# Start-up and chunk-boundary rescheduling in the decoder-layer kernel: split first feature load, TensorE warm-up matmuls, and reordered ScalarE and VectorE work

A Trainium2 kernel in raw Bass, reviewed for correctness before it was run.

## The reference

~~~python
import numpy as np
import jax
import jax.numpy as jnp
def _softmax(x, axis=-1):
    return jax.nn.softmax(x, axis=axis)
def _gelu(x):
    return jax.nn.gelu(x, approximate=True)
def _silu(x):
    return jax.nn.silu(x)
def _sigmoid(x):
    return jax.nn.sigmoid(x)
def _layernorm(x, axis=-1, eps=1e-05):
    m = jnp.mean(x, axis=axis, keepdims=True)
    v = jnp.var(x, axis=axis, keepdims=True)
    return (x - m) / jnp.sqrt(v + eps)
def _scatter_add(tgt, idx, src, axis=0):
    return tgt.at[idx].add(src)
def _segment_sum(src, seg, n):
    return jax.ops.segment_sum(src, seg, n)
kernel_name = 'mk_decoder_postln_d1_seqx_r4_56c701'
def setup_inputs(seed: int=0):
    np.random.seed(seed)
    _w = jnp.asarray
    def _rec_inputs():
        import jax
        import jax.numpy as jnp
        _rk = jax.random.key(seed)
        x = -0.0005207 + 1.001 * jax.random.normal(jax.random.fold_in(_rk, 1), (1, 2048, 256), jnp.float32)
        _lenS = 2048 - jax.random.randint(jax.random.fold_in(_rk, 7), (1,), 0, max(1, 2048 // 4) + 1, jnp.int32)
        _lenS2 = 1601 - jax.random.randint(jax.random.fold_in(_rk, 8), (1,), 0, max(1, 1601 // 4) + 1, jnp.int32)
        _ctx_1024P = jax.random.normal(jax.random.fold_in(_rk, 11), (1, 16, 256), jnp.float32)
        _ctx_1024c = jax.random.dirichlet(jax.random.fold_in(_rk, 511), 0.3 * jnp.ones((16,), jnp.float32), (1, 1601))
        _ctx_1024t = jnp.einsum('bsk,bkd->bsd', _ctx_1024c, _ctx_1024P)
        _ctx_1024t = _ctx_1024t * jax.lax.rsqrt(jnp.mean(jnp.square(_ctx_1024t)) + 1e-12) * 0.953939
        ctx_1024 = -5.72187e-05 + 0.999849 * (_ctx_1024t + 0.3 * jax.random.normal(jax.random.fold_in(_rk, 611), (1, 1601, 256), jnp.float32))
        return (x, ctx_1024)
    x, ctx_1024 = _rec_inputs()
    def _L0_attn_setup():
        import jax, jax.numpy as jnp
        import numpy as np
        B, S, D, K = (4, 1024, 256, 64)
        key = jax.random.key(seed)
        kx, kq, kk, kv, ko = jax.random.split(key, 5)
        scale = 1.0 / np.sqrt(D)
        return {'x': jax.random.normal(kx, (B, S, D), dtype=jnp.float32), 'Wq': jax.random.uniform(kq, (K, D), dtype=jnp.float32, minval=-scale, maxval=scale), 'Wk': jax.random.uniform(kk, (K, D), dtype=jnp.float32, minval=-scale, maxval=scale), 'Wv': jax.random.uniform(kv, (K, D), dtype=jnp.float32, minval=-scale, maxval=scale), 'Wo': jax.random.uniform(ko, (D, K), dtype=jnp.float32, minval=-1.0 / np.sqrt(K), maxval=1.0 / np.sqrt(K))}
    _L0_attn_all = _L0_attn_setup()
    _L0_attn_in = {k: v for k, v in _L0_attn_all.items() if k in ('Wq', 'Wk', 'Wv', 'Wo')}
    del _L0_attn_all
    def _L0_xattn_setup():
        import jax, jax.numpy as jnp
        import numpy as np
        key = jax.random.key(seed)
        ks = jax.random.split(key, 5)
        b, n_q, n_kv = (16, 128, 1024)
        query_dim, context_dim, heads, dim_head = (256, 256, 16, 64)
        inner = heads * dim_head
        x = jax.random.normal(ks[0], (b, n_q, query_dim), dtype=jnp.float32)
        context = jax.random.normal(ks[1], (b, n_kv, context_dim), dtype=jnp.float32)
        Wq = jax.random.normal(ks[2], (query_dim, inner), dtype=jnp.float32) * query_dim ** (-0.5)
        Wkv = jax.random.normal(ks[3], (context_dim, 2 * inner), dtype=jnp.float32) * context_dim ** (-0.5)
        Wout = jax.random.normal(ks[4], (inner, query_dim), dtype=jnp.float32) * inner ** (-0.5)
        bout = jnp.zeros((query_dim,), dtype=jnp.float32)
        return {'x': x, 'context': context, 'Wq': Wq, 'Wkv': Wkv, 'Wout': Wout, 'bout': bout}
    _L0_xattn_all = _L0_xattn_setup()
    _L0_xattn_in = {k: v for k, v in _L0_xattn_all.items() if k in ('Wq', 'Wkv', 'Wout', 'bout')}
    del _L0_xattn_all
    def _L0_ffn_setup():
        import jax, jax.numpy as jnp
        import numpy as np
        D_IN, D_HID = (256, 1024)
        def _ternary(key, shape):
            return jax.random.randint(key, shape, -1, 2).astype(jnp.float32)
        def _tlin(x, w, s):
            return jnp.einsum('bsi,oi->bso', x, w) * s
        key = jax.random.key(seed)
        ks = jax.random.split(key, 12)
        inv = lambda fan: 1.0 / np.sqrt(fan).astype(np.float32)
        return {'x': jax.random.normal(ks[0], (4, 512, D_IN), dtype=jnp.float32), 'w1_w': _ternary(ks[1], (D_HID, D_IN)), 'w1_s': jax.random.uniform(ks[2], (D_HID,), dtype=jnp.float32) * inv(D_IN), 'w2_w': _ternary(ks[3], (D_HID, D_IN)), 'w2_s': jax.random.uniform(ks[4], (D_HID,), dtype=jnp.float32) * inv(D_IN), 'h1_w': _ternary(ks[5], (D_HID, D_HID)), 'h1_s': jax.random.uniform(ks[6], (D_HID,), dtype=jnp.float32) * inv(D_HID), 'h2_w': _ternary(ks[7], (D_HID, D_HID)), 'h2_s': jax.random.uniform(ks[8], (D_HID,), dtype=jnp.float32) * inv(D_HID), 'w3_w': _ternary(ks[9], (D_IN, D_HID)), 'w3_s': jax.random.uniform(ks[10], (D_IN,), dtype=jnp.float32) * inv(D_HID)}
    _L0_ffn_all = _L0_ffn_setup()
    _L0_ffn_in = {k: v for k, v in _L0_ffn_all.items() if k in ('w1_w', 'w1_s', 'w2_w', 'w2_s', 'h1_w', 'h1_s', 'h2_w', 'h2_s', 'w3_w', 'w3_s')}
    del _L0_ffn_all
    return {'x': x, 'ctx_1024': ctx_1024, 'L0_attn_Wq': _L0_attn_in['Wq'], 'L0_attn_Wk': _L0_attn_in['Wk'], 'L0_attn_Wv': _L0_attn_in['Wv'], 'L0_attn_Wo': _L0_attn_in['Wo'], 'L0_xattn_Wq': _L0_xattn_in['Wq'], 'L0_xattn_Wkv': _L0_xattn_in['Wkv'], 'L0_xattn_Wout': _L0_xattn_in['Wout'], 'L0_xattn_bout': _L0_xattn_in['bout'], 'L0_ffn_w1_w': _L0_ffn_in['w1_w'], 'L0_ffn_w1_s': _L0_ffn_in['w1_s'], 'L0_ffn_w2_w': _L0_ffn_in['w2_w'], 'L0_ffn_w2_s': _L0_ffn_in['w2_s'], 'L0_ffn_h1_w': _L0_ffn_in['h1_w'], 'L0_ffn_h1_s': _L0_ffn_in['h1_s'], 'L0_ffn_h2_w': _L0_ffn_in['h2_w'], 'L0_ffn_h2_s': _L0_ffn_in['h2_s'], 'L0_ffn_w3_w': _L0_ffn_in['w3_w'], 'L0_ffn_w3_s': _L0_ffn_in['w3_s']}
def reference(x, ctx_1024, L0_attn_Wq, L0_attn_Wk, L0_attn_Wv, L0_attn_Wo, L0_xattn_Wq, L0_xattn_Wkv, L0_xattn_Wout, L0_xattn_bout, L0_ffn_w1_w, L0_ffn_w1_s, L0_ffn_w2_w, L0_ffn_w2_s, L0_ffn_h1_w, L0_ffn_h1_s, L0_ffn_h2_w, L0_ffn_h2_s, L0_ffn_w3_w, L0_ffn_w3_s):
    import jax
    import jax.numpy as jnp
    def _L0_attn_ref(x, Wq, Wk, Wv, Wo):
        import jax, jax.numpy as jnp
        import numpy as np
        B, S, D, K = (4, 1024, 256, 64)
        Q = jax.nn.elu(x @ Wq.T) + 1.0
        Kf = jax.nn.elu(x @ Wk.T) + 1.0
        V = x @ Wv.T
        KV_sum = jnp.cumsum(Kf[..., :, None] * V[..., None, :], axis=1)
        K_sum = jnp.cumsum(Kf, axis=1)
        num = jnp.einsum('bsk,bskm->bsm', Q, KV_sum)
        den = jnp.einsum('bsk,bsk->bs', Q, K_sum)[..., None]
        out = num / (den + 1e-06)
        return out @ Wo.T
    def _L0_xattn_ref(x, context, Wq, Wkv, Wout, bout):
        import jax, jax.numpy as jnp
        import numpy as np
        heads, dim_head = (16, 64)
        b, n_q, _ = x.shape
        n_kv = context.shape[1]
        scale = dim_head ** (-0.5)
        q = x @ Wq
        kv = context @ Wkv
        k, v = jnp.split(kv, 2, axis=-1)
        def split_heads(t):
            bb, n, _ = t.shape
            return t.reshape(bb, n, heads, dim_head).transpose(0, 2, 1, 3)
        q, k, v = map(split_heads, (q, k, v))
        i_idx = jnp.arange(n_q)[:, None]
        j_idx = jnp.arange(n_kv)[None, :]
        mask = j_idx % n_q == i_idx
        sim = jnp.einsum('bhid,bhjd->bhij', q, k) * scale
        max_neg = -jnp.finfo(sim.dtype).max
        sim = jnp.where(mask[None, None, :, :], sim, max_neg)
        attn = jax.nn.softmax(sim, axis=-1)
        out = jnp.einsum('bhij,bhjd->bhid', attn, v)
        out = out.transpose(0, 2, 1, 3).reshape(b, n_q, heads * dim_head)
        return out @ Wout + bout
    def _L0_ffn_ref(x, w1_w, w1_s, w2_w, w2_s, h1_w, h1_s, h2_w, h2_s, w3_w, w3_s):
        import jax, jax.numpy as jnp
        import numpy as np
        D_IN, D_HID = (256, 1024)
        def _ternary(key, shape):
            return jax.random.randint(key, shape, -1, 2).astype(jnp.float32)
        def _tlin(x, w, s):
            return jnp.einsum('bsi,oi->bso', x, w) * s
        h = jax.nn.silu(_tlin(x, w1_w, w1_s)) * _tlin(x, w2_w, w2_s)
        h = jax.nn.gelu(_tlin(h, h1_w, h1_s), approximate=False)
        h = jax.nn.gelu(_tlin(h, h2_w, h2_s), approximate=False)
        return _tlin(h, w3_w, w3_s)
    x = _layernorm(x + _L0_attn_ref(x, L0_attn_Wq, L0_attn_Wk, L0_attn_Wv, L0_attn_Wo), axis=-1)
    x = _layernorm(x + _L0_xattn_ref(x, ctx_1024, L0_xattn_Wq, L0_xattn_Wkv, L0_xattn_Wout, L0_xattn_bout), axis=-1)
    x = _layernorm(x + _L0_ffn_ref(x, L0_ffn_w1_w, L0_ffn_w1_s, L0_ffn_w2_w, L0_ffn_w2_s, L0_ffn_h1_w, L0_ffn_h1_s, L0_ffn_h2_w, L0_ffn_h2_s, L0_ffn_w3_w, L0_ffn_w3_s), axis=-1)
    return x
_drawn_inputs = setup_inputs
def setup_inputs(seed=0):
    import zlib
    import numpy as np
    out = dict(_drawn_inputs(seed))
    spreads = {'L0_xattn_bout': (0.0, 0.1)}
    factors = {'L0_attn_Wq': 8.0,
     'L0_attn_Wk': 8.0,
     'L0_attn_Wv': 3.565,
     'L0_attn_Wo': 3.83,
     'L0_ffn_w1_w': 8.0,
     'L0_ffn_w1_s': 8.0,
     'L0_ffn_w2_w': 8.0,
     'L0_ffn_w2_s': 8.0,
     'L0_ffn_h1_w': 8.0,
     'L0_ffn_h1_s': 8.0,
     'L0_ffn_h2_w': 8.0,
     'L0_ffn_h2_s': 8.0,
     'L0_ffn_w3_w': 8.0,
     'L0_ffn_w3_s': 8.0}
    for name, (base, spread) in spreads.items():
        noise = np.random.default_rng([zlib.crc32(name.encode()), seed]).standard_normal(out[name].shape)
        drawn = base * np.exp(spread * noise) if base else spread * noise
        out[name] = jnp.asarray(drawn.astype(out[name].dtype))
    for name, factor in factors.items():
        out[name] = (out[name] * factor).astype(out[name].dtype)
    return out
~~~

## The kernel before

This version passed the check below.

Parts that the change does not touch are left out, as marked.

~~~python
from contextlib import ExitStack
import concourse.bass as bass
from concourse import mybir
ALU = mybir.AluOpType
ACT = mybir.ActivationFunctionType
AX = mybir.AxisListType
F32 = mybir.dt.float32
F32R = mybir.dt.float32r
I32 = mybir.dt.int32
P = 128
S = 2048
SC = 1601
D = 256
DK = D // P
KH = 64
INNER = 1024
IK = INNER // P
F = 1024
FK = F // P
T = 512
CHUNKS = S // T
MEAN_TILE = -(-SC // P)
TT = T // P
LAST_CTX = MEAN_TILE + 1 - (CHUNKS - 1) * TT
LAST_KEYS = SC - (CHUNKS - 1) * T
assert 0 < LAST_CTX <= TT
EPS = 1e-5
DEN_EPS = 1e-6
W1, W2, H1, H2, W3 = 0, DK * F, 2 * DK * F, 2 * DK * F + FK * F, 2 * DK * F + 2 * FK * F
WCOLS = W3 + FK * D
EARLY = 2 * CHUNKS
ECOLS = H2 // EARLY
LATE = 10
LCOLS = (WCOLS - H2) // LATE
assert ECOLS * EARLY == H2 and LCOLS * LATE == WCOLS - H2
PIECES = EARLY + LATE
PAIRS = 3
GATE_SLOTS = FK
HID_SLOTS = FK // 2
OUT_SLOTS = TT // 2
SLOTS = GATE_SLOTS + 2 * HID_SLOTS + OUT_SLOTS
TILES = 3 * FK
HF = 3
LAST_PARTS = [(0, 2), (2, 3), (3, 4)]
STORES = CHUNKS - 1 + len(LAST_PARTS)
LO_PIECES = GATE_SLOTS + 2 * HID_SLOTS * 4 + OUT_SLOTS * 4
assert SLOTS % PAIRS == 0 and TILES % HF == 0 and LCOLS == F
def decoder_layer(nc, x_tok, x_feat, ctx_feat, wqkv_d, wo_d, wv_d, wout_d, bout_d, ffn_w, scales_d, w3s_d, out):
    with ExitStack() as ctx:
        def sem(name):
            return ctx.enter_context(nc.semaphore(name))
        def keep(name, shape, dt=F32):
            return ctx.enter_context(nc.sbuf_tensor(name, shape, dt))
        W = keep("W", [P, WCOLS], F32R)
        x2_all = keep("x2_all", [P, CHUNKS, TT * D])
        x2T_all = keep("x2T_all", [P, DK, S])
        scales = keep("scales", [P, 4 * FK])
        w3s = keep("w3s", [P, D])
        stats = keep("stats", [P, TT, 6])
        mv = [keep(f"mv{i}", [P, TT, 2]) for i in range(3)]
        rstd = [keep(f"rstd{i}", [P, TT]) for i in range(3)]
        shift = [keep(f"shift{i}", [P, TT]) for i in range(2)]
        eps = keep("eps", [P, TT])
        zero = keep("zero", [P, TT])
# ... lines 65 to 69 left out
        def area(stack):
            return lambda name, shape, dt=F32: stack.enter_context(nc.sbuf_tensor(name, shape, dt))
        with ExitStack() as attention:
            with ExitStack() as low:
# ... lines 74 to 76 left out
                ctx_chunk = sb("ctx_chunk", [P, DK, T])
                xT = sb("xT", [P, DK, T])
                e_k = sb("e_k", [P, TT, KH])
                r_k = sb("r_k", [P, TT, KH])
# ... lines 81 to 87 left out
                kv1 = sb("kv1", [P, TT, 2 * KH + 1])
                sT = sb("sT", [P, TT, P])
                state = sb("state", [KH, TT + 1, KH + 1])
                numT = sb("numT", [KH + 1, T])
                den = sb("den", [P, TT])
                rden = sb("rden", [P, TT])
# ... lines 94 to 121 left out
        ps = ctx.enter_context(nc.psum_tensor("ps", [P, 8, 512], F32))
        QK, KV, SC_B, ND_B, Y_B, U_B = 0, 1, 2, 3, 4, 6
        kv_ps = ps[:, KV, :].rearrange("p (t c) -> p t c", t=TT)
        s_ps = ps[:, SC_B, :].rearrange("p (t c) -> p t c", t=TT)
        y_ps = ps[:, Y_B:Y_B + 2, :].rearrange("p b (t c) -> p (b t) c", t=2)
        u_ps = ps[:, U_B:U_B + 2, :].rearrange("p b (t c) -> p (b t) c", t=2)
        delta_ps = ps[0:KH, ND_B, 0:TT * (KH + 1)].rearrange("p (t c) -> p t c", t=TT)
        numT_ps = ps[0:KH + 1, ND_B, :]
        den_ps = [ps[:, bank, 0:TT] for bank in (QK, ND_B)]
        wvo_ps = [ps[:, U_B + c, 0:D] for c in range(DK)]
        x2T_ps = [ps[:, U_B + c, :] for c in range(DK)]
        flag_ps = ps[0:1, U_B, 0:1]
        got_xT, got_xt, got_wqkv, got_wo = sem("got_xT"), sem("got_xt"), sem("got_wqkv"), sem("got_wo")
        got_wv, got_wout, got_ctx, got_bout = sem("got_wv"), sem("got_wout"), sem("got_ctx"), sem("got_bout")
        got_scales, got_w3s = sem("got_scales"), sem("got_w3s")
        got_stage = [sem("got_stage0"), sem("got_stage1")]
        got_late = [sem("got_late0"), sem("got_late1")]
        got_again, stored = sem("got_again"), sem("stored")
        ident_zero, ident_made = sem("ident_zero"), sem("ident_made")
        mask_one, mask_made = sem("mask_one"), sem("mask_made")
        dve_consts = sem("dve_consts")
        wvo_done, qkv_done, sd_done, u_done = sem("wvo_done"), sem("qkv_done"), sem("sd_done"), sem("u_done")
        num_done, den_done, y_done, tr_done, flag_sum = sem("num_done"), sem("den_done"), sem("y_done"), sem("tr_done"), sem("flag_sum")
        wvo_copied, qkv_acted, u_copied = sem("wvo_copied"), sem("qkv_acted"), sem("u_copied")
        num_copied, x2T_copied, w_rounded = sem("num_copied"), sem("x2T_copied"), sem("w_rounded")
        x2_kept = sem("x2_kept")
        x1_made, x2_made, ctx_summed = sem("x1_made"), sem("x2_made"), sem("ctx_summed")
        mean_step, tail_filled = sem("mean_step"), sem("tail_filled")
        sT_made, state_step, elu_made = sem("sT_made"), sem("state_step"), sem("elu_made")
        den_step, res1_made, res2_made = sem("den_step"), sem("res1_made"), sem("res2_made")
        stats_made = [sem(f"stats{i}_made") for i in (1, 2, 3)]
        mv_made = [sem(f"mv{i}_made") for i in (1, 2, 3)]
        w_looked, weights_looked, flag_made = sem("w_looked"), sem("weights_looked"), sem("flag_made")
        ub_made = sem("ub_made")
        pool_consts, pool_step = sem("pool_consts"), sem("pool_step")
        norm_ready = [sem(f"norm{i}_ready") for i in (1, 2, 3)]
        slot_done = sem("slot_done")
        xs_hi_made, xs_ready = sem("xs_hi_made"), sem("xs_ready")
        silu_made, gate_made = sem("silu_made"), sem("gate_made")
        gelu_made = sem("gelu_made")
        hi_made, h_ready = sem("hi_made"), sem("h_ready")
        out_read = sem("out_read")
        tile_done, tile_read = sem("tile_done"), sem("tile_read")
        out_added, out_made = sem("out_added"), sem("out_made")
        lo_made, lo_used = sem("lo_made"), sem("lo_used")
        block = ctx.enter_context(nc.Block())
        @block.sync
        def _(sp):
            sp.dma_start(xT[:, :, :], x_feat[0]).then_inc(got_xT, 16)
            sp.dma_start(wv[:, :, :], wv_d).then_inc(got_wv, 16)
            sp.dma_start(wout[:, :, :], wout_d).then_inc(got_wout, 16)
            def load_piece(n, i):
                sp.dma_start(stage[i][:, :], ffn_w[:, bass.ds((2 * n + i) * ECOLS, ECOLS)]).then_inc(got_stage[i], 16)
            def load_xT(n):
                sp.wait_ge(qkv_done, n)
                sp.dma_start(xT[:, :, :], x_feat[bass.ds(n, 1)].rearrange("a p k t -> (a p) k t")).then_inc(got_xT, 16)
            def load_ctx(n, cols=T):
                sp.wait_ge(u_done, n)
                sp.wait_ge(ctx_summed, n)
                sp.dma_start(ctx_chunk[:, :, 0:cols], ctx_feat[:, :, bass.ds(n * T, cols)]).then_inc(got_ctx, 16)
            def keep_x2(n):
                sp.wait_ge(x2_made, n + 1)
                sp.dma_start(x2_all[:, bass.ds(n, 1), :].rearrange("p a c -> p (a c)"),
                             x2[:, :, :].rearrange("p t d -> p (t d)")).then_inc(x2_kept, 16)
            def chunk(n, ctx_cols=T, xT_left=True, first=False, last=False):
                if xT_left:
                    load_xT(n + 2)
# ... lines 189 to 201 left out
            load_piece(0, 1)
            chunk(0, first=True)
            with sp.Fori(1, CHUNKS - 2) as n:
                chunk(n)
            chunk(CHUNKS - 2, ctx_cols=LAST_KEYS, xT_left=False)
            chunk(CHUNKS - 1, xT_left=False, last=True)
            sp.wait_ge(res1_made, CHUNKS)
            for i in range(LATE):
# ... lines 210 to 259 left out
        def _(pool):
# ... lines 261 to 272 left out
            def factors(which, n, done, c0=0, c1=TT):
# ... lines 274 to 280 left out
                nc.gpsimd.tensor_tensor(rstd[which][:, cols], rstd[which][:, cols], minus_half[:, cols],
                                        ALU.pow).then_inc(norm_ready[which] if last else pool_step, 1)
                if not last:
                    pool.wait_ge(pool_step, done + 2)
# ... lines 285 to 311 left out
        def _(act):
# ... lines 313 to 319 left out
            act.dma_start(xt[:, :, :], x_tok[0]).then_inc(got_xt, 16)
            def qkv_parts(m, first=False):
                act.wait_ge(qkv_done, m + 1)
                nc.scalar.activation(e_qk[:, :], ps[:, QK, :], ACT.Exp)
                nc.scalar.activation(r_qk[:, :], ps[:, QK, :], ACT.Relu)
                nc.scalar.activation(e_k[:, :, :], kv_ps[:, :, 0:KH], ACT.Exp)
                nc.scalar.activation(r_k[:, :, :], kv_ps[:, :, 0:KH], ACT.Relu)
                if not first:
                    act.wait_ge(num_done, m)
                nc.scalar.copy(kv1[:, :, KH:2 * KH], kv_ps[:, :, KH:2 * KH]).then_inc(qkv_acted, 1)
            def round_piece(n, i):
                act.wait_ge(got_stage[i], 16 * (n + 1))
                nc.scalar.copy(W[:, bass.ds((2 * n + i) * ECOLS, ECOLS)], stage[i][:, :]).then_inc(w_rounded, 1)
            def round_late(i):
                act.wait_ge(got_late[i % 2], 16 * (i // 2 + 1))
                c = H2 + i * LCOLS
                nc.scalar.copy(W[:, c:c + LCOLS], late_stage[i % 2][:, :]).then_inc(w_rounded, 1)
            def first_norm(n):
                act.wait_ge(norm_ready[0], n + 1)
# ... lines 339 to 341 left out
                a.then_inc(x1_made, 1)
            def second_norm(n, first=False):
                act.wait_ge(tr_done, n + 1)
                if not first:
# ... lines 346 to 350 left out
                a.then_inc(x2_made, 1)
            def sum_ctx(n, keys=T, first=False):
                act.wait_ge(got_ctx, 16 * (n + 1))
                if not first:
                    act.wait_ge(ctx_summed, n)
                for k in range(DK):
                    a = nc.scalar.activation(ctx_again[:, k, 0:keys], ctx_chunk[:, k, 0:keys], ACT.Copy,
                                             accum_out=ctx_sums[:, k, bass.ds(n, 1)])
                a.then_inc(ctx_summed, 1)
            def keep_x2T(n):
                act.wait_ge(tr_done, n + 2)
                for k in range(DK):
                    c = nc.scalar.copy(x2T_all[:, k, bass.ds(n * T, T)], x2T_ps[k])
                c.then_inc(x2T_copied, 1)
            def chunk(n, step):
                last = step == CHUNKS - 1
                sum_ctx(n, LAST_KEYS if last else T, first=step == 0)
                if step >= 2:
                    second_norm(n - 2, first=step == 2)
                act.wait_ge(elu_made, n + 1)
                if not last:
                    qkv_parts(n + 1)
                else:
                    act.wait_ge(x2T_copied, 3)
                    split_x_hi(0)
                act.wait_ge(num_done, n + 1)
                nc.scalar.copy(numT[:, :], numT_ps).then_inc(num_copied, 1)
                if step >= 1:
                    first_norm(n - 1)
                if not last:
                    round_piece(n, 0)
                act.wait_ge(u_done, n + 1)
                if step >= 1:
                    act.wait_ge(res2_made, n)
                if not last:
                    nc.scalar.copy(ub[:, :, :], u_ps).then_inc(u_copied, 1)
                    round_piece(n, 1)
                else:
                    nc.scalar.copy(ub[:, 0:LAST_CTX, :], u_ps[:, 0:LAST_CTX, :])
                    mean_u = u_ps[:, LAST_CTX - 1, :].unsqueeze(1).to_broadcast([P, TT - LAST_CTX, D])
                    nc.scalar.copy(ub[:, LAST_CTX:TT, :], mean_u).then_inc(u_copied, 1)
                if step >= 2 and not last:
                    keep_x2T(n - 2)
            def split_x_hi(n):
                nc.scalar.copy(xs[0][:, :, :], x2T_all[:, :, bass.ds(n * T, T)]).then_inc(xs_hi_made, 1)
            qkv_parts(0, first=True)
            act.wait_ge(wvo_done, 1)
            for c in range(DK):
                cp = nc.scalar.copy(wvo[:, c, :], wvo_ps[c])
            cp.then_inc(wvo_copied, 1)
            chunk(0, 0)
# ... lines 402 to 405 left out
            def hi(n, tile):
                h = h1 if tile // FK != 1 else h2
                nc.scalar.copy(h[0][:, tile % FK, :], hf[tile % HF][:, :]).then_inc(hi_made, 1)
            def ffn(n, base=0, first=False, last=False):
                for m in range(GATE_SLOTS + 1):
                    if m < GATE_SLOTS:
                        act.wait_ge(slot_done, SLOTS * n + m + 1)
                        if m >= HF:
                            act.wait_ge(h_ready, TILES * n + m - HF + 1)
                        nc.scalar.activation(hf[m % HF][:, :], ps[:, 2 * (m % PAIRS), :], ACT.Silu,
                                             scale=scales[:, m:m + 1]).then_inc(silu_made, 1)
                    if m:
# ... lines 418 to 421 left out
                    if first and m == GATE_SLOTS:
                        keep_x2T(CHUNKS - 3)
                        round_piece(CHUNKS - 1, 1)
                        second_norm(CHUNKS - 2)
                        first_norm(CHUNKS - 1)
                for layer in range(2):
                    if layer == 1 and not last:
                        act.wait_ge(slot_done, SLOTS * n + GATE_SLOTS)
                        split_x_hi(n + 1 - base)
                    for j in range(HID_SLOTS):
                        slot = GATE_SLOTS + layer * HID_SLOTS + j
                        act.wait_ge(slot_done, SLOTS * n + slot + 1)
                        for b in range(2):
                            tile = FK * (layer + 1) + 2 * j + b
                            act.wait_ge(h_ready, TILES * n + tile - HF + 1)
                            s = FK * (layer + 2) + 2 * j + b
                            nc.scalar.activation(hf[tile % HF][:, :], ps[:, 2 * (slot % PAIRS) + b, :], ACT.Gelu,
                                                 scale=scales[:, s:s + 1]).then_inc(gelu_made, 1)
                        if first and layer == 0 and j == 0:
                            act.wait_ge(res2_made, CHUNKS)
                        if first and layer == 0 and j == HID_SLOTS - 1:
                            act.wait_ge(x2_kept, 16 * CHUNKS)
                        for b in range(2):
                            tile = FK * (layer + 1) + 2 * j + b
                            act.wait_ge(gelu_made, 2 * FK * n + tile - FK + 1)
                            hi(n, tile)
                        if first and layer == 0:
                            round_late(2 * j)
                            round_late(2 * j + 1)
                            if j == 0:
                                keep_x2T(CHUNKS - 2)
                            if j == 1:
                                second_norm(CHUNKS - 1)
                            if j == 2:
                                keep_x2T(CHUNKS - 1)
                        if first and layer == 1 and j < 2:
                            round_late(2 * HID_SLOTS + j)
            act.wait_ge(got_scales, 16)
            ffn(0, first=True)
            with act.Fori(1, CHUNKS - 1) as n:
                ffn(n)
            ffn(CHUNKS - 1, last=True)
            act.wait_ge(flag_made, 1)
            finer = act.value_load(flag[0:1, 0:1], min_val=0, max_val=1)
            with act.If(finer > 0):
                split_x_hi(0)
                with act.Fori(CHUNKS, 2 * CHUNKS - 1) as n:
                    ffn(n, base=CHUNKS)
                ffn(2 * CHUNKS - 1, base=CHUNKS, last=True)
        @block.vector
        def _(dve):
            nc.vector.memset(den_pick[0:KH, :], 0.0)
            nc.vector.memset(den_pick[KH:KH + 1, :], 1.0)
            nc.vector.memset(ones[:, :], 1.0)
            nc.vector.memset(kv1[:, :, 2 * KH:2 * KH + 1], 1.0).then_inc(dve_consts, 1)
            def elu(m):
                dve.wait_ge(qkv_acted, m + 1)
                nc.vector.scalar_tensor_tensor(qT[:, :], e_qk[0:KH, :], 1.0, r_qk[0:KH, :], ALU.min, ALU.add)
                nc.vector.scalar_tensor_tensor(kT[:, :], e_qk[KH:P, :], 1.0, r_qk[KH:P, :], ALU.min, ALU.add)
                nc.vector.scalar_tensor_tensor(kv1[:, :, 0:KH], e_k[:, :, :], 1.0, r_k[:, :, :],
                                               ALU.min, ALU.add).then_inc(elu_made, 1)
            def look(g, source, c, cols):
                dve.wait_ge(w_rounded, g + 1)
                nc.vector.scalar_tensor_tensor(source[:, :], source[:, :], 1.0, W[:, bass.ds(c, cols)].bitcast(F32),
                                               ALU.mult, ALU.not_equal,
                                               accum_out=unequal[:, bass.ds(g, 1)]).then_inc(w_looked, 1)
            def look_early(n, i):
                look(2 * n + i, stage[i], (2 * n + i) * ECOLS, ECOLS)
            def look_late(i):
                look(EARLY + i, late_stage[i % 2], H2 + i * LCOLS, LCOLS)
            def moments(which, n, src, tiles=range(TT)):
                for t in tiles:
                    s = nc.vector.bn_stats(stats[:, t, :], src[:, t, :])
                s.then_inc(stats_made[which], 1)
                dve.wait_ge(dve_consts, 1)
                dve.wait_ge(stats_made[which], n + 1)
                for t in tiles:
                    s = nc.vector.bn_aggr(mv[which][:, t, :], stats[:, t, :])
                s.then_inc(mv_made[which], 1)
            def scores(n, first=False):
                dve.wait_ge(sd_done, n + 1)
                nc.vector.tensor_tensor(sT[:, :, :], s_ps, mask[:, :, :], ALU.mult).then_inc(sT_made, 1)
                if not first:
                    dve.wait_ge(state_step, (TT + 1) * n)
                    nc.vector.tensor_copy(state[:, 0, :], state[:, TT, :]).then_inc(state_step, 1)
                else:
                    nc.vector.memset(state[:, 0, :], 0.0).then_inc(state_step, 1)
                for t in range(TT):
# ... lines 510 to 512 left out
            def fill_mean():
# ... lines 514 to 522 left out
                s.then_inc(tail_filled, 1)
            def second_residual(n, first=False):
                dve.wait_ge(x1_made, n + 1)
                dve.wait_ge(ub_made, n + 1)
# ... lines 527 to 529 left out
            def second_moments(n):
                dve.wait_ge(res2_made, n + 1)
                moments(1, n, res2)
            def denominators(n, last=False):
                dve.wait_ge(den_done, n + 1)
                nc.vector.tensor_scalar(den[:, :], den_ps[last], DEN_EPS, None, ALU.add).then_inc(den_step, 1)
# ... lines 536 to 540 left out
                dve.wait_ge(got_xt, 16 * (n + 1))
                for t in range(TT):
                    s = nc.vector.scalar_tensor_tensor(res1[:, t, :], y_ps[:, t, :], rden[:, t:t + 1], xt[:, t, :],
                                                       ALU.mult, ALU.add)
                s.then_inc(res1_made, 1)
            def first_moments(n):
                dve.wait_ge(res1_made, n + 1)
                moments(0, n, res1)
            def chunk(n, step):
                if step:
                    look_early(n - 1, 0)
                    first_moments(n - 1)
                    look_early(n - 1, 1)
                dve.wait_ge(num_done, n + 1)
                elu(n + 1)
                if step:
                    second_residual(n - 1, first=step == 1)
                scores(n + 1)
                if step:
                    second_moments(n - 1)
                denominators(n)
                first_residual(n)
            def last_chunk(n):
                fill_mean()
                first_moments(n - 1)
                dve.wait_ge(u_done, CHUNKS)
                split_x_lo(0, 0)
                denominators(n, last=True)
                look_early(n - 1, 0)
                second_residual(n - 1)
                dve.wait_ge(res2_made, CHUNKS - 1)
                first_residual(n)
                second_moments(n - 1)
            def split_x_lo(n, chunk_of_x):
                dve.wait_ge(xs_hi_made, n + 1)
                nc.vector.tensor_tensor(xs[1][:, :, :], x2T_all[:, :, bass.ds(chunk_of_x * T, T)],
                                        xs[0][:, :, :].bitcast(F32), ALU.subtract).then_inc(xs_ready, 1)
            elu(0)
            dve.wait_ge(mask_made, 1)
            scores(0, first=True)
            chunk(0, 0)
            chunk(1, 1)
# ... lines 583 to 585 left out
            def lo(n, tile):
                h = h1 if tile // FK != 1 else h2
                dve.wait_ge(hi_made, TILES * n + tile + 1)
                nc.vector.tensor_tensor(h[1][:, tile % FK, :], hf[tile % HF][:, :],
# ... lines 590 to 592 left out
            def third_norm(n, count, t0, t1, step):
                tiles = range(t0, t1)
                if step == 0:
# ... lines 596 to 598 left out
                    moments(2, count - 1, fin, tiles)
                else:
                    dve.wait_ge(norm_ready[2], count)
                    for t in tiles:
                        s = nc.vector.tensor_scalar(fin[:, t, :], fin[:, t, :], mv[2][:, t, 0:1], rstd[2][:, t:t + 1],
                                                    ALU.subtract, ALU.mult)
                    s.then_inc(out_made, 1)
            def ffn(n, finer=False, first=False, last=False):
                base, extra = (CHUNKS, STORES - CHUNKS) if finer else (0, 0)
                def weights_lo(i, hi_part):
                    dve.wait_ge(got_again, 16 * (LO_PIECES * (n - base) + i + 1))
# ... lines 610 to 634 left out
                for layer in range(2):
                    if layer == 1 and not last:
                        split_x_lo(n + 1, n + 1 - base)
                    for j in range(HID_SLOTS):
                        if finer:
                            for m in (2 * j, 2 * j + 1):
                                for k in (0, FK // 2):
                                    weights_lo(i, hidden_w[layer][:, k:k + FK // 2, m * P:(m + 1) * P])
                                    i += 1
                        for b in range(2):
                            lo(n, FK * (layer + 1) + 2 * j + b)
                        if first and not finer:
                            if layer == 0:
                                look_late(2 * j)
                                look_late(2 * j + 1)
                            elif j < 2:
                                look_late(2 * HID_SLOTS + j)
                        if not first and layer == 0 and j < 2:
                            third_norm(n - 1 - base, n + extra, 0, TT, step=j)
                def take_output(part, t0, t1):
# ... lines 655 to 659 left out
                    if whole:
                        dve.wait_ge(slot_done, SLOTS * n + slot + 1)
                    else:
                        dve.wait_ge(tile_done, n + 1)
                    nc.vector.tensor_tensor(fin[:, t0:t1, :], ps[:, bank:bank + t1 - t0, 0:D],
                                            w3s[:, :].unsqueeze(1).to_broadcast([P, t1 - t0, D]),
                                            ALU.mult).then_inc(out_read if whole else tile_read, 1)
                    if last and whole:
                        dve.wait_ge(out_read, OUT_SLOTS * n + t0 // 2 + 1)
                    elif last:
                        dve.wait_ge(tile_read, n // CHUNKS + 1)
                    if last:
                        third_norm(n - base, n + extra + part + 1, t0, t1, step=0)
                for part, (t0, t1) in enumerate(LAST_PARTS if last else ((0, 2), (2, 4))):
                    if finer and t0 % 2 == 0:
                        for k in range(0, FK, 2):
# ... lines 676 to 681 left out
            dve.wait_ge(got_w3s, 16)
            ffn(0, first=True)
            dve.wait_ge(w_looked, PIECES)
            nc.vector.tensor_reduce(unequal_sum[:, :], unequal[:, :], axis=AX.X, op=ALU.add).then_inc(weights_looked, 1)
            with dve.Fori(1, CHUNKS - 1) as n:
                ffn(n)
            dve.wait_ge(flag_sum, 1)
            nc.vector.tensor_scalar(flag[:, :], flag_ps, 0.0, None, ALU.is_gt).then_inc(flag_made, 1)
            ffn(CHUNKS - 1, last=True)
            dve.wait_ge(flag_made, 1)
            finer = dve.value_load(flag[0:1, 0:1], min_val=0, max_val=1)
            with dve.If(finer > 0):
                split_x_lo(CHUNKS, 0)
                ffn(CHUNKS, finer=True, first=True)
                with dve.Fori(CHUNKS + 1, 2 * CHUNKS - 1) as n:
                    ffn(n, finer=True)
                ffn(2 * CHUNKS - 1, finer=True, last=True)
        @block.tensor
        def _(pe):
            def qkv(m):
                pe.wait_ge(got_xT, 16 * (m + 1))
                for k in range(DK):
                    nc.tensor.matmul(ps[:, QK, :], wqkv[:, k, 0:2 * KH], xT[:, k, :], start=(k == 0), stop=(k == DK - 1))
                for t in range(TT):
                    for k in range(DK):
                        mm = nc.tensor.matmul(kv_ps[:, t, :], xT[:, k, t * P:(t + 1) * P], wqkv[:, k, KH:3 * KH],
                                              start=(k == 0), stop=(k == DK - 1))
                mm.then_inc(qkv_done, 1)
            def transposes(n):
                pe.wait_ge(x2_made, n + 1)
                for k in range(DK):
                    for t in range(TT):
                        mm = nc.tensor.transpose(x2T_ps[k][:, t * P:(t + 1) * P], x2[:, t, k * P:(k + 1) * P], ident[:, :])
                mm.then_inc(tr_done, 1)
            def scores(n, first=False):
                pe.wait_ge(elu_made, n + 1)
                if not first:
                    pe.wait_ge(num_copied, n)
                for t in range(TT):
                    nc.tensor.matmul(s_ps[:, t, :], kT[:, t * P:(t + 1) * P], qT[:, t * P:(t + 1) * P], start=True, stop=True)
                for t in range(TT):
                    mm = nc.tensor.matmul(delta_ps[:, t, :], kv1[:, t, 0:KH], kv1[:, t, KH:2 * KH + 1], start=True, stop=True)
                mm.then_inc(sd_done, 1)
            def chunk(n, step):
# ... lines 726 to 728 left out
                if not last:
                    qkv(n + 1)
                pe.wait_ge(sT_made, n + 1)
                pe.wait_ge(state_step, (TT + 1) * (n + 1))
                for t in range(TT):
                    cols = slice(t * P, (t + 1) * P)
                    nc.tensor.matmul(numT_ps[:, cols], kv1[:, t, KH:2 * KH + 1], sT[:, t, :], start=True, stop=False)
                    mm = nc.tensor.matmul(numT_ps[:, cols], state[:, t, :], qT[:, cols], start=False, stop=True)
                mm.then_inc(num_done, 1)
                pe.wait_ge(got_ctx, 16 * (n + 1))
                if last:
                    pe.wait_ge(tail_filled, 1)
                if step:
                    pe.wait_ge(u_copied, n)
                    pe.wait_ge(x2T_copied, n)
                for t in range(LAST_CTX if last else TT):
                    for k in range(DK):
                        mm = nc.tensor.matmul(u_ps[:, t, :], ctx_chunk[:, k, t * P:(t + 1) * P], wvo[:, k, :],
                                              start=(k == 0), stop=(k == DK - 1))
                mm.then_inc(u_done, 1)
                if not last:
                    scores(n + 1)
                pe.wait_ge(num_copied, n + 1)
                for t in range(TT):
                    cols = slice(t * P, (t + 1) * P)
                    mm = nc.tensor.matmul(den_ps[last][:, t:t + 1], numT[:, cols], den_pick[:, :], start=True, stop=True)
                mm.then_inc(den_done, 1)
                if step:
                    pe.wait_ge(res1_made, n)
                for t in range(TT):
                    cols = slice(t * P, (t + 1) * P)
                    mm = nc.tensor.matmul(y_ps[:, t, :], numT[0:KH, cols], wo[:, :], start=True, stop=True)
                mm.then_inc(y_done, 1)
                if step >= 2 and not last:
                    pe.wait_ge(u_copied, n + 1)
                    transposes(n - 2)
            pe.sem_inc(tr_done, 1)
            pe.wait_ge(got_wqkv, 16)
            qkv(0)
            pe.wait_ge(got_wv, 16)
            pe.wait_ge(got_wout, 16)
            for c in range(DK):
                for k in range(IK):
                    mm = nc.tensor.matmul(wvo_ps[c], wv[:, k, c * P:(c + 1) * P], wout[:, k, :],
                                          start=(k == 0), stop=(k == IK - 1))
            mm.then_inc(wvo_done, 1)
            pe.wait_ge(dve_consts, 1)
            scores(0, first=True)
            pe.wait_ge(wvo_copied, 1)
            pe.wait_ge(ident_made, 1)
            pe.wait_ge(got_wo, 16)
            chunk(0, 0)
            chunk(1, 1)
            with pe.Fori(2, CHUNKS - 1) as n:
                chunk(n, 2)
            chunk(CHUNKS - 1, CHUNKS - 1)
            def ffn(n, finer=False, first=False):
                def bank(slot, b):
                    return ps[:, 2 * (slot % PAIRS) + b, :]
                def pair_free(slot):
                    if slot == 0:
# ... lines 790 to 796 left out
                    elif slot < PAIRS + GATE_SLOTS:
                        pe.wait_ge(gate_made, GATE_SLOTS * n + slot - PAIRS + 1)
                    else:
                        pe.wait_ge(gelu_made, 2 * FK * n + 2 * (slot - PAIRS - GATE_SLOTS + 1))
                def weights_in(pieces):
# ... lines 802 to 806 left out
                for m in range(GATE_SLOTS):
                    pair_free(m)
                    if finer:
                        pe.wait_ge(lo_made, piece + 1)
                        piece += 1
                        for b in range(2):
                            for k in range(DK):
                                c = (DK * b + k) * P
                                for part in range(2):
                                    mm = nc.tensor.matmul(bank(m, b), w_lo[:, c:c + P], xs[part][:, k, :],
                                                          start=(k == 0 and part == 0), stop=False)
                        mm.then_inc(lo_used, 1)
                    for b, w in enumerate((W1, W2)):
                        for k in range(DK):
                            c = w + k * F + m * P
                            for part in range(2):
                                mm = nc.tensor.matmul(bank(m, b), W[:, c:c + P], xs[part][:, k, :],
                                                      start=(k == 0 and part == 0 and not finer),
                                                      stop=(k == DK - 1 and part == 1))
# ... lines 826 to 829 left out
                for layer, (w, h) in enumerate(((H1, h1), (H2, h2))):
                    for j in range(HID_SLOTS):
                        slot = GATE_SLOTS + layer * HID_SLOTS + j
                        pair_free(slot)
                        if finer:
                            pe.wait_ge(h_ready, TILES * n + (layer + 1) * FK)
                            for b in range(2):
                                for k0 in (0, FK // 2):
# ... lines 838 to 845 left out
                        for k in range(FK):
                            if j == 0:
                                pe.wait_ge(h_ready, TILES * n + layer * FK + k + 1)
                            if j == 0:
                                rows_end = w + (k + 1) * F
# ... lines 851 to 894 left out
            pe.wait_ge(weights_looked, 1)
            nc.tensor.matmul(flag_ps, unequal_sum[:, :], ones[:, :], start=True, stop=True).then_inc(flag_sum, 1)
            ffn(CHUNKS - 1)
            pe.wait_ge(flag_made, 1)
# ... lines 899 to 902 left out
_IN = ["x_tok", "x_feat", "ctx_feat", "wqkv", "wo", "wv", "wout", "bout", "ffn_w", "scales", "w3s"]
def kernel(x, ctx_1024, L0_attn_Wq, L0_attn_Wk, L0_attn_Wv, L0_attn_Wo, L0_xattn_Wq, L0_xattn_Wkv, L0_xattn_Wout,
# ... lines 905 to 930 left out
    args = [nc.dram_tensor("in_" + name, arrays[name].shape, mybir.dt.from_np(arrays[name].dtype), kind="ExternalInput").ap() for name in _IN]
    out = nc.dram_tensor("layer_out", (CHUNKS, P, TT * D), F32, kind="ExternalOutput").ap()
# ... lines 933 to 937 left out
~~~

## The change

The change shortens the start-up and several stalls without altering the arithmetic. The first `xT` load is split by feature half so that the first QKV matmul can start once half the data is there, and two matmuls on a zeroed `sT` keep TensorE busy while the inputs arrive. In the attention chunks the `numT` copy and `denominators` move ahead of work that is off the critical path. In the first FFN chunk `second_norm(CHUNKS - 1)` moves ahead of two weight-rounding steps.

~~~diff
--- before.py
+++ after.py
@@ -42,8 +42,9 @@
 TILES = 3 * FK
 HF = 3
 LAST_PARTS = [(0, 2), (2, 3), (3, 4)]
 STORES = CHUNKS - 1 + len(LAST_PARTS)
+WARM_UP = 2
 LO_PIECES = GATE_SLOTS + 2 * HID_SLOTS * 4 + OUT_SLOTS * 4
 assert SLOTS % PAIRS == 0 and TILES % HF == 0 and LCOLS == F
 def decoder_layer(nc, x_tok, x_feat, ctx_feat, wqkv_d, wo_d, wv_d, wout_d, bout_d, ffn_w, scales_d, w3s_d, out):
     with ExitStack() as ctx:
@@ -138,9 +139,9 @@
         got_late = [sem("got_late0"), sem("got_late1")]
         got_again, stored = sem("got_again"), sem("stored")
         ident_zero, ident_made = sem("ident_zero"), sem("ident_made")
         mask_one, mask_made = sem("mask_one"), sem("mask_made")
-        dve_consts = sem("dve_consts")
+        zeros_made, dve_consts = sem("zeros_made"), sem("dve_consts")
         wvo_done, qkv_done, sd_done, u_done = sem("wvo_done"), sem("qkv_done"), sem("sd_done"), sem("u_done")
         num_done, den_done, y_done, tr_done, flag_sum = sem("num_done"), sem("den_done"), sem("y_done"), sem("tr_done"), sem("flag_sum")
         wvo_copied, qkv_acted, u_copied = sem("wvo_copied"), sem("qkv_acted"), sem("u_copied")
         num_copied, x2T_copied, w_rounded = sem("num_copied"), sem("x2T_copied"), sem("w_rounded")
@@ -166,9 +167,10 @@
         lo_made, lo_used = sem("lo_made"), sem("lo_used")
         block = ctx.enter_context(nc.Block())
         @block.sync
         def _(sp):
-            sp.dma_start(xT[:, :, :], x_feat[0]).then_inc(got_xT, 16)
+            for k in range(DK):
+                sp.dma_start(xT[:, k, :], x_feat[0][:, k, :]).then_inc(got_xT, 16)
             sp.dma_start(wv[:, :, :], wv_d).then_inc(got_wv, 16)
             sp.dma_start(wout[:, :, :], wout_d).then_inc(got_wout, 16)
             def load_piece(n, i):
                 sp.dma_start(stage[i][:, :], ffn_w[:, bass.ds((2 * n + i) * ECOLS, ECOLS)]).then_inc(got_stage[i], 16)
@@ -369,13 +371,13 @@
                     second_norm(n - 2, first=step == 2)
                 act.wait_ge(elu_made, n + 1)
                 if not last:
                     qkv_parts(n + 1)
-                else:
+                act.wait_ge(num_done, n + 1)
+                nc.scalar.copy(numT[:, :], numT_ps).then_inc(num_copied, 1)
+                if last:
                     act.wait_ge(x2T_copied, 3)
                     split_x_hi(0)
-                act.wait_ge(num_done, n + 1)
-                nc.scalar.copy(numT[:, :], numT_ps).then_inc(num_copied, 1)
                 if step >= 1:
                     first_norm(n - 1)
                 if not last:
                     round_piece(n, 0)
@@ -444,15 +446,15 @@
                         for b in range(2):
                             tile = FK * (layer + 1) + 2 * j + b
                             act.wait_ge(gelu_made, 2 * FK * n + tile - FK + 1)
                             hi(n, tile)
+                        if first and layer == 0 and j == 1:
+                            second_norm(CHUNKS - 1)
                         if first and layer == 0:
                             round_late(2 * j)
                             round_late(2 * j + 1)
                             if j == 0:
                                 keep_x2T(CHUNKS - 2)
-                            if j == 1:
-                                second_norm(CHUNKS - 1)
                             if j == 2:
                                 keep_x2T(CHUNKS - 1)
                         if first and layer == 1 and j < 2:
                             round_late(2 * HID_SLOTS + j)
@@ -469,8 +471,9 @@
                     ffn(n, base=CHUNKS)
                 ffn(2 * CHUNKS - 1, base=CHUNKS, last=True)
         @block.vector
         def _(dve):
+            nc.vector.memset(sT[:, :, :], 0.0).then_inc(zeros_made, 1)
             nc.vector.memset(den_pick[0:KH, :], 0.0)
             nc.vector.memset(den_pick[KH:KH + 1, :], 1.0)
             nc.vector.memset(ones[:, :], 1.0)
             nc.vector.memset(kv1[:, :, 2 * KH:2 * KH + 1], 1.0).then_inc(dve_consts, 1)
@@ -555,11 +558,11 @@
                 elu(n + 1)
                 if step:
                     second_residual(n - 1, first=step == 1)
                 scores(n + 1)
+                denominators(n)
                 if step:
                     second_moments(n - 1)
-                denominators(n)
                 first_residual(n)
             def last_chunk(n):
                 fill_mean()
                 first_moments(n - 1)
@@ -697,11 +700,14 @@
                     ffn(n, finer=True)
                 ffn(2 * CHUNKS - 1, finer=True, last=True)
         @block.tensor
         def _(pe):
-            def qkv(m):
-                pe.wait_ge(got_xT, 16 * (m + 1))
+            def qkv(m, first=False):
+                if not first:
+                    pe.wait_ge(got_xT, 16 * (m + DK))
                 for k in range(DK):
+                    if first:
+                        pe.wait_ge(got_xT, 16 * (k + 1))
                     nc.tensor.matmul(ps[:, QK, :], wqkv[:, k, 0:2 * KH], xT[:, k, :], start=(k == 0), stop=(k == DK - 1))
                 for t in range(TT):
                     for k in range(DK):
                         mm = nc.tensor.matmul(kv_ps[:, t, :], xT[:, k, t * P:(t + 1) * P], wqkv[:, k, KH:3 * KH],
@@ -762,10 +768,13 @@
                 if step >= 2 and not last:
                     pe.wait_ge(u_copied, n + 1)
                     transposes(n - 2)
             pe.sem_inc(tr_done, 1)
+            pe.wait_ge(zeros_made, 1)
+            for _ in range(WARM_UP):
+                nc.tensor.matmul(ps[:, U_B, :], sT[:, 0, :], sT[:, :, :].rearrange("p t c -> p (t c)"), start=True, stop=True)
             pe.wait_ge(got_wqkv, 16)
-            qkv(0)
+            qkv(0, first=True)
             pe.wait_ge(got_wv, 16)
             pe.wait_ge(got_wout, 16)
             for c in range(DK):
                 for k in range(IK):
~~~

## The check

The check is the build for the chip, then a run in the instruction-level simulator with its race detector on. The run must end, and the outputs must be finite and agree with the reference within bounds. The ways it can end:

A. it passes
B. a data race: two accesses to the same memory (SBUF, PSUM or DRAM) that nothing orders, a PSUM bank conflict among them
C. a semaphore race: a wait that different increments can meet, or an increment or clear that is not ordered with a wait and can change what the wait sees
D. deadlock or hang: instructions wait on each other for ever, whether the build finds the cycle, the simulator stops, or the run times out
E. NaN or inf turns up in an output or on the way
F. wrong values: finite, but they differ from the reference by more than the check allows
G. a read of memory that was never written or still holds another tile's data, or an access out of bounds
H. the build refuses the kernel: no space, an operand or instruction that the hardware rules do not allow, or a check of the builder such as low-precision accumulation
I. the chip stops the program with an error

## The review, before the run

**`got_xT`, first trip (highest risk).** SP now issues two DMAs back to back: `sp.dma_start(xT[:, k, :], x_feat[0][:, k, :]).then_inc(got_xT, 16)` for k = 0 and 1. No wait stands between them and both add to one semaphore. PE then waits `pe.wait_ge(got_xT, 16 * (k + 1))`, which is 16 before it reads `xT[:, 0, :]` and 32 before it reads `xT[:, 1, :]`.

The wait for 32 is sound because it needs everything. The wait for 16 is not tied to the k = 0 DMA. Either transfer's 16 can meet it, and so can a mix such as 10 + 6.

The Trainium skill's page "DMA: Bandwidth & Descriptors" says that completion is not FIFO per issuing engine. It also says that two DMAs in flight on one semaphore can satisfy a wait before the earlier one has landed, and it asks for one semaphore per in-flight slot. Issuing both from SP therefore does not order them.

The rest of the visible code keeps that discipline. `got_stage` and `got_late` are pairs, and `got_wv`, `got_wout`, `got_wqkv` and `got_wo` are separate. The old single `xT` load had only one DMA in flight. A race detector that asks which increments can satisfy a wait should object here, before any value is wrong.

**`got_xT`, later trips.** The first chunk leaves 32 and each later load adds 16. `16 * (m + DK)` gives 48, 64 and 80 for m = 1, 2, 3, which are the exact totals. `load_xT(n)` waits `qkv_done >= n`, so only one load is in flight. Safe.

**Warm-up matmuls.** DVE zeroes all of `sT` and increments `zeros_made`; PE waits for 1, so the read is initialised. `scores(0)` overwrites `sT` only after `sd_done >= 1`. PE raises that after the warm-up matmuls in its in-order stream. The output is 512 fp32 columns, one bank, in `U_B`. The next writer there is the `wvo_ps` matmul on the same engine with `start=(k == 0)`, so no stale accumulation remains. Operands are 128x128 and 128x512. Safe, provided the `sT` slot aliases no input load in the omitted allocations.

**`numT` before `split_x_hi(0)`.** `num_copied` now rises earlier and `xs[0]` is written later. The `num_done` wait is kept. `split_x_lo(0, 0)` still waits `xs_hi_made`. The `x2T_copied >= 3` wait counts ACT's own earlier increments. No cycle.

**`denominators(n)` before `second_moments(n - 1)`.** `den_done` n + 1 needs `num_copied`, `scores(n + 1)` and PE order. None of these needs `mv_made[1]` of chunk n - 1, and `second_norm(n - 1)` runs on ACT only in chunk n + 1. `den` and `rden` keep their single writer, and bank `QK` is read earlier than before. `stats` is still used in DVE order with its own waits. No cycle.

**`second_norm(CHUNKS - 1)` earlier.** It waits `tr_done >= 4`, which `keep_x2T(CHUNKS - 2)` at j = 0 has already waited for (2 + 2). `res2_made >= CHUNKS` was also waited for at j = 0. No call for the last second moments appears in DVE's visible hidden-layer loop, so they should precede `look_late(2)`. The doubt is SP's omitted order: if `keep_x2(2)` came after late load 4, which needs `round_late(2)`, there would be a deadlock. A placement that late is unlikely.

**Numerics and build.** The values computed are unchanged. The split DMA has matching `[P, T]` sides, and one more semaphore should fit.

The place that deserves the least trust is `pe.wait_ge(got_xT, 16 * (k + 1))` at k = 0.

Chances: A 0.20, B 0.07, C 0.65, D 0.04, E 0.01, F 0.01, G 0.01, H 0.01, I 0.00.

Forecast: C.

## The result

The version failed with a semaphore race.

~~~text
SemaphoreRace: PE (I-3334) waits for semaphore $100 got_xT >= 16, which can be met by SP (I-52) (incremented it to 16) and also by SP (I-53) (incremented it to 32): on hardware the wait may pass after either.
~~~

## The repair

A later version passed the same check. Against the failing version:

~~~diff
--- before.py
+++ after.py
@@ -126,18 +126,19 @@
         s_ps = ps[:, SC_B, :].rearrange("p (t c) -> p t c", t=TT)
         y_ps = ps[:, Y_B:Y_B + 2, :].rearrange("p b (t c) -> p (b t) c", t=2)
         u_ps = ps[:, U_B:U_B + 2, :].rearrange("p b (t c) -> p (b t) c", t=2)
         delta_ps = ps[0:KH, ND_B, 0:TT * (KH + 1)].rearrange("p (t c) -> p t c", t=TT)
         numT_ps = ps[0:KH + 1, ND_B, :]
         den_ps = [ps[:, bank, 0:TT] for bank in (QK, ND_B)]
         wvo_ps = [ps[:, U_B + c, 0:D] for c in range(DK)]
         x2T_ps = [ps[:, U_B + c, :] for c in range(DK)]
         flag_ps = ps[0:1, U_B, 0:1]
+        got_xT_rest = sem("got_xT_rest")
         got_xT, got_xt, got_wqkv, got_wo = sem("got_xT"), sem("got_xt"), sem("got_wqkv"), sem("got_wo")
         got_wv, got_wout, got_ctx, got_bout = sem("got_wv"), sem("got_wout"), sem("got_ctx"), sem("got_bout")
         got_scales, got_w3s = sem("got_scales"), sem("got_w3s")
         got_stage = [sem("got_stage0"), sem("got_stage1")]
         got_late = [sem("got_late0"), sem("got_late1")]
         got_again, stored = sem("got_again"), sem("stored")
         ident_zero, ident_made = sem("ident_zero"), sem("ident_made")
         mask_one, mask_made = sem("mask_one"), sem("mask_made")
         zeros_made, dve_consts = sem("zeros_made"), sem("dve_consts")
@@ -162,20 +163,20 @@
         gelu_made = sem("gelu_made")
         hi_made, h_ready = sem("hi_made"), sem("h_ready")
         out_read = sem("out_read")
         tile_done, tile_read = sem("tile_done"), sem("tile_read")
         out_added, out_made = sem("out_added"), sem("out_made")
         lo_made, lo_used = sem("lo_made"), sem("lo_used")
         block = ctx.enter_context(nc.Block())
         @block.sync
         def _(sp):
-            for k in range(DK):
-                sp.dma_start(xT[:, k, :], x_feat[0][:, k, :]).then_inc(got_xT, 16)
+            sp.dma_start(xT[:, 0, :], x_feat[0][:, 0, :]).then_inc(got_xT, 16)
+            sp.dma_start(xT[:, 1:DK, :], x_feat[0][:, 1:DK, :]).then_inc(got_xT_rest, 16)
             sp.dma_start(wv[:, :, :], wv_d).then_inc(got_wv, 16)
             sp.dma_start(wout[:, :, :], wout_d).then_inc(got_wout, 16)
             def load_piece(n, i):
                 sp.dma_start(stage[i][:, :], ffn_w[:, bass.ds((2 * n + i) * ECOLS, ECOLS)]).then_inc(got_stage[i], 16)
             def load_xT(n):
                 sp.wait_ge(qkv_done, n)
                 sp.dma_start(xT[:, :, :], x_feat[bass.ds(n, 1)].rearrange("a p k t -> (a p) k t")).then_inc(got_xT, 16)
             def load_ctx(n, cols=T):
                 sp.wait_ge(u_done, n)
@@ -696,23 +697,22 @@
             with dve.If(finer > 0):
                 split_x_lo(CHUNKS, 0)
                 ffn(CHUNKS, finer=True, first=True)
                 with dve.Fori(CHUNKS + 1, 2 * CHUNKS - 1) as n:
                     ffn(n, finer=True)
                 ffn(2 * CHUNKS - 1, finer=True, last=True)
         @block.tensor
         def _(pe):
             def qkv(m, first=False):
-                if not first:
-                    pe.wait_ge(got_xT, 16 * (m + DK))
+                pe.wait_ge(got_xT, 16 * (m + 1))
                 for k in range(DK):
-                    if first:
-                        pe.wait_ge(got_xT, 16 * (k + 1))
+                    if first and k == 1:
+                        pe.wait_ge(got_xT_rest, 16)
                     nc.tensor.matmul(ps[:, QK, :], wqkv[:, k, 0:2 * KH], xT[:, k, :], start=(k == 0), stop=(k == DK - 1))
                 for t in range(TT):
                     for k in range(DK):
                         mm = nc.tensor.matmul(kv_ps[:, t, :], xT[:, k, t * P:(t + 1) * P], wqkv[:, k, KH:3 * KH],
                                               start=(k == 0), stop=(k == DK - 1))
                 mm.then_inc(qkv_done, 1)
             def transposes(n):
                 pe.wait_ge(x2_made, n + 1)
                 for k in range(DK):
~~~

## Which parts matter

Each of these was run through the same check:

- only the part of the repair at lines 135 to 135 (from `got_xT, got_xt, got_wqkv, got_wo = sem("got_xT"), sem("got_xt"), sem("`) of the failing version: failed with a semaphore race, as before
- the repair without its part at lines 171 to 172 (from `for k in range(DK):`) of the failing version: failed with a semaphore race, as before
- the repair without its part at lines 705 to 709 (from `if not first:`) of the failing version: deadlocked ("DeadlockException: Deadlock detected! / simulate(): machine quiescent with 55 timeline(s) still parked — deadlock: /   core 0 I-1659: parked on SemWait { wait: SyncWait { sync_type: semaphore, id: 133, ant_name: Some("qkv_acted"), wait_mode: sem_ge_imm, wait_value: Some(1), wait_reg: None }, receive_overhead_ns: 7 }")

## Why

**The fault.** SP starts the first feature load as two DMAs with no wait between them: `sp.dma_start(xT[:, k, :], x_feat[0][:, k, :]).then_inc(got_xT, 16)`, for k = 0 and k = 1. Both add 16 to `got_xT`. PE, in `qkv(0, first=True)`, runs `pe.wait_ge(got_xT, 16 * (k + 1))`. At k = 0 that is a wait for 16, and the matmul after it reads `xT[:, 0, :]`.

The wait is meant to stand for the k = 0 half, but a count of 16 does not say which transfer supplied it. No other printed wait on `got_xT` asks for 16: at k = 1 the value is 32, and for later trips `16 * (m + DK)` gives 48, 64 and 80. So the tool's wait, PE (I-3334), is the k = 0 wait. Every later `load_xT` first waits for `qkv_done`, so the first two increments are the pair of halves: SP (I-52) to 16 and SP (I-53) to 32. The simulator saw them in that order and reports that either could have released the wait.

The wait for 32 needs both transfers in full, so it does not have this ambiguity.

**The repair.** Three parts act together.

- `got_xT_rest = sem("got_xT_rest")` supplies a second semaphore. Run alone, it left the race as before, because nothing used it.
- The SP lines send half 0 to `got_xT` and `xT[:, 1:DK, :]` to `got_xT_rest`. Without this part the race stayed: both halves still added to `got_xT` while PE waited for 16.
- The PE lines wait for `got_xT` at `16 * (m + 1)` and, on the first trip at k = 1, for `got_xT_rest` at 16. Without this part the kernel deadlocked.

In that deadlock PE's code order in `qkv(0)` is the wait for 16, the first matmul, then the wait for 32. The first load gives `got_xT` only 16. The next increment comes from a `load_xT`, which stands behind `sp.wait_ge(qkv_done, n)`, and `qkv_done` rises only at the end of `qkv(0)`. PE therefore waits for SP and SP for PE. The printed wait on `qkv_acted` at 1 is downstream: ACT raises it only after `qkv_done`.

This is a cure, not a silenced check. Each of the two semaphores now has one DMA in flight at a time, and each wait is for its full count. The later totals fall to 32, 48 and 64, matching `16 * (m + 1)`.

**Unrelated lines.** The warm-up matmuls, `zeros_made`, the earlier `numT` copy, the earlier `denominators` and the moved `second_norm` are unchanged in the version that passed.

**Not settled.** No run shows whether the failing version's values would have been right in the simulator. A smaller change that keeps both halves on `got_xT` and makes PE wait once for 32 should also be unambiguous, at the cost of the early start; not run.

## On a chip

It could do harm on a chip: the k = 0 matmul could read parts of `xT[:, 0, :]` that have not landed and give wrong Q and K for the first chunk. This rests on the Trainium skill's page "DMA: Bandwidth & Descriptors", which says that completion is not FIFO per issuing engine and reports stale partitions on trn2 when two DMAs in flight shared a semaphore. No chip run of this kernel is shown.

## The review in hindsight

The review was right, and the deciding step was "The wait for 16 is not tied to the k = 0 DMA. Either transfer's 16 can meet it". It asked which increments could supply the count instead of assuming that issue order on SP fixes completion order, and the tool's message says the same of I-52 and I-53.

It also separated the sound wait for 32 from the ambiguous one, and compared the new code with the kernel's own pairs, `got_stage` and `got_late`. That comparison points to the shape of the repair, one semaphore per transfer in flight.

Its two remaining doubts, that the earlier `second_norm(CHUNKS - 1)` might deadlock with SP's left-out order and that `sT` might alias an input load, are closed by the later version, which keeps both changes and passes. No real flaw shows in the reasoning.

## What to carry to other kernels

When one DMA is split so that a consumer can start on the first piece, check whether the pieces share a semaphore. When the pieces are issued with no wait between them, a wait below the full total does not say which piece has landed, even when one engine issued both; give each such transfer its own semaphore, or wait for the whole sum of their increments. Move the producer's increments and the consumer's counts in the same edit: here the producer half alone deadlocked and the consumer half alone kept the race.
